# A change to a kernel

A Trainium2 kernel in Tile for eight cores. Each change is traced through the code before it is run; then its result is given, and at the end why.

## The inputs

From the reference program:

~~~python
kernel_name = 'mk_perceiver_d1_seqx_r2_6412f3'
~~~

The reference program's inputs, by name, type and shape, before any split over the cores:

~~~text
x: bfloat16 [1, 512, 1024]
ctx_512: bfloat16 [1, 8192, 256]
L0_xattn_Wq: bfloat16 [1024, 1024]
L0_xattn_Wkv_expand: bfloat16 [2048, 256]
L0_xattn_Wout: bfloat16 [1024, 1024]
L0_attn_w_gate: bfloat16 [5632, 1024]
L0_attn_norm_gate: bfloat16 [1024]
L0_attn_w_down: bfloat16 [1024, 2816]
L0_attn_norm_down: bfloat16 [2816]
L0_ffn_rms_weight: bfloat16 [1024]
L0_ffn_router_w: bfloat16 [1024, 8]
L0_ffn_w_gate: bfloat16 [8, 1024, 512]
L0_ffn_w_up: bfloat16 [8, 1024, 512]
L0_ffn_w_down: bfloat16 [8, 512, 1024]
L0_ffn_sw_gate: bfloat16 [1024, 512]
L0_ffn_sw_up: bfloat16 [1024, 512]
L0_ffn_sw_down: bfloat16 [512, 1024]
~~~

## The kernel

This version passes the check below.

~~~python
from concourse import mybir
import concourse.bass as bass
from concourse.masks import make_identity
BF = mybir.dt.bfloat16
F32 = mybir.dt.float32
I32 = mybir.dt.int32
ALU = mybir.AluOpType
ACT = mybir.ActivationFunctionType
AX = mybir.AxisListType
G = [list(range(8))]
MAGIC = 12582912.0
ALL = ("core_a", "core_b", "hbm")
CAP = 32
MAN = {mybir.EngineType.PE, mybir.EngineType.DVE, mybir.EngineType.Activation, mybir.EngineType.SP}
def input_shard_spec():
    return {
        "L0_xattn_Wq": (ALL, None),
        "L0_xattn_Wout": (ALL, None),
        "L0_attn_w_down": (None, ALL),
        "L0_attn_norm_down": (ALL,),
    }
def bcast(ap, p):
    return bass.AP(ap.tensor, ap.offset, [[0, p]] + [list(d) for d in ap.ap])
def kernel(tc, ins, outs):
    nc = tc.nc
    pid = nc.sync.partition_id()
    pid_a = nc.scalar.partition_id()
    V, A, T, PL = nc.vector, nc.scalar, nc.tensor, nc.gpsimd
    share = {
        "gn": ("gn", 1), "yb": ("gn", 1),
        "probs": ("R", 1), "yr": ("R", 1),
        "woT": ("W", 1), "xa": ("W", 1),
        "pT": ("J", 1),
        "xT": ("A", 1), "qnT": ("A", 1), "wab": ("WAB", 1), "wdab": ("WAB", 1), "swg": ("WAB", 1),
        "xt": ("xt", 1), "swd": ("xt", 1), "wqc": ("wqc", 1), "z2": ("wqc", 1), "wq": ("wq", 1), "zr": ("wq", 1), "junk": ("junk", 1), "x3": ("junk", 1), "er": ("A", 1), "sd": ("J", 1), "eb": ("gn", 1),
        "fe_g": ("eg", 1), "eg": ("eg", 1), "fe_u": ("eu", 1), "eu": ("eu", 1), "fe_d": ("ed", 1), "ed": ("ed", 1),
    }
    with tc.sbuf_pool(name="sb", bufs=1) as sb, tc.psum_pool(name="ps", bufs=1) as ps:
        def S(name, shape, dt=BF):
            tag, bufs = share.get(name, (name, 1))
            return sb.tile(shape, dt, name=name, tag=tag, bufs=bufs)
        def SB(name, shape, dt, tag, bufs=2):
            return sb.tile(shape, dt, name=name, tag=tag, bufs=bufs)
        def P(name, shape=None, dt=F32, tag="mm", bufs=5):
            return ps.tile(shape or [128, 512], dt, name=name, tag=tag, bufs=bufs)
        def PT(name, shape):
            return ps.tile(shape, BF, name=name, tag="tp", bufs=2)
        def exch(dst, src, pat, kind, stream=None):
            with tc.collective(replica_groups=G, shared_outs=[dst], sems=1, stream=stream) as cc:
                (r,) = cc.sems
                inc = cc.remote_dma_broadcast_einops(dst, src, remote_sem=r, **{kind: pat})
                cc.wait_inc(r, inc, acquire=[dst])
        def after(inst, dep):
            tc.add_manual_dep(
                inst.ins, dep.ins.name,
                mybir.DependencyInfo(mybir.DependencyClass.Sync, mybir.DependencyReason.DATA),
                reason="hold the load",
            )
        def load(out, in_, dep=None, eng=None):
            i = (eng or nc.sync).dma_start(out=out, in_=in_)
            if dep is not None:
                after(i, dep)
            return i
        lo, hi = slice(0, 64), slice(64, 128)
        halves = (lo, hi)
        region = tc.manual_schedule(engines=MAN)
        region.__enter__()
        zb = S("zb", [128, 512])
        V.memset(zb[:], 0.0)
        def warm(n):
            p = P("warm")
            for _ in range(n):
                T.matmul(p[:], lhsT=zb[:, :128], rhs=zb[:], start=True, stop=True)
        wq = S("wq", [128, 1024])
        load(wq[:], ins["L0_xattn_Wq"][:, :])
        xs = S("xs", [128, 512])
        for h in range(2):
            load(xs[halves[h], :], ins["x"][0][bass.ds(pid_a * 64, 64), 512 * h : 512 * h + 512], eng=nc.scalar)
        dum = S("dum", [1, 1], F32)
        A.activation(dum[:], zb[:1, :1], ACT.Exp)
        ctx = S("ctx", [128, 4, 256])
        load(ctx[:], ins["ctx_512"][0, 0:512, :].rearrange("(a p) f -> p a f", p=128))
        xt = S("xt", [128, 4, 1024])
        load(xt[:, 3, :], ins["x"][0][384:512, :])
        wkv = S("wkv", [128, 2, 256])
        load(wkv[:], ins["L0_xattn_Wkv_expand"].rearrange("(j r) f -> r j f", j=2)[bass.ds(pid * 128, 128), :, :])
        for i in (2, 1, 0):
            load(xt[:, i, :], ins["x"][0][128 * i : 128 * i + 128, :])
        wo = S("wo", [128, 1024])
        load(wo[:], ins["L0_xattn_Wout"][:, :])
        gn = S("gn", [128, 6, 1024])
        wg_in = ins["L0_attn_w_gate"]
        def load_gn(h, part, dep=None):
            r0 = pid * 352 + 2816 * h
            if part == 0:
                load(gn[:, 3 * h : 3 * h + 2, :], wg_in[bass.ds(r0, 256), :].rearrange("(a p) f -> p a f", p=128), dep)
            else:
                load(gn[:96, 3 * h + 2, :], wg_in[bass.ds(r0 + 256, 96), :], dep)
        identf = S("identf", [128, 128], F32)
        make_identity(nc, identf[:])
        ident = S("ident", [128, 128])
        V.tensor_copy(ident[:], identf[:])
        magic = S("magic", [128, 1], F32)
        PL.memset(magic[:], MAGIC)
        mhalf = S("mhalf", [128, 4], F32)
        PL.memset(mhalf[:], -0.5)
        phalf = S("phalf", [128, 4], F32)
        PL.memset(phalf[:], 0.5)
        def power(name, in_ap, n, e):
            o = S(name, [128, n], F32)
            PL.tensor_tensor(out=o[:], in0=in_ap, in1=e[:, :n], op=ALU.pow)
            return o
        def lnstats(name, src):
            st = S(name + "_st", [128, 12], F32)
            V.bn_stats(st[:, 0:6], src)
            V.tensor_copy(st[lo, 6:12], st[hi, 0:6])
            V.tensor_copy(st[hi, 6:12], st[lo, 0:6])
            mv = S(name + "_mv", [128, 2], F32)
            V.bn_aggr(mv[:], st[:])
            return mv
        def transpose_halves(name, src):
            pt = PT(name + "_p", [128, 4, 2, 64])
            for kk in range(4):
                T.transpose(pt[:, kk].rearrange("p h i -> p (h i)"), src[:, 128 * kk : 128 * kk + 128], ident[:])
            o = S(name, [128, 8, 64])
            V.tensor_copy(o[:].rearrange("p (h kk) i -> p kk h i", h=2), pt[:])
            return o
        zf = S("zf", [128, 128], F32)
        PL.memset(zf[:], 0.0)
        maskf = S("maskf", [128, 128], F32)
        PL.affine_select(out=maskf[:], in_=zf[:], pattern=[[-1, 128]], compare_op=ALU.is_ge, fill=-1e30, base=0, channel_multiplier=1)
        mask = S("mask", [128, 128])
        PL.tensor_copy(mask[:], maskf[:])
        onesf = S("onesf", [128, 128], F32)
        PL.memset(onesf[:], 1.0)
        ones = S("ones", [128, 128])
        PL.memset(ones[:], 1.0)
        trif = S("trif", [64, 64], F32)
        PL.affine_select(out=trif[:], in_=onesf[:64, :64], pattern=[[1, 64]], compare_op=ALU.is_gt, fill=0.0, base=0, channel_multiplier=-1)
        tri = S("tri", [64, 64])
        PL.tensor_copy(tri[:], trif[:])
        iota = S("iota", [128, CAP], F32)
        PL.iota(iota[:], pattern=[[1, CAP]], base=0, channel_multiplier=0, allow_small_or_imprecise_dtypes=True)
        mod16 = S("mod16", [128, 16], F32)
        V.tensor_reduce(out=mod16[:], in_=identf[:].rearrange("q (r p) -> q p r", p=16), axis=AX.X, op=ALU.add)
        sel = S("sel", [128, 4, 64])
        PL.memset(sel[:], 0.0)
        for t in range(4):
            PL.tensor_copy(sel[:, t, t::4], mod16[:])
        rsx = S("rsx", [64, 8, 1], F32)
        rsq = S("rsq", [128, 4, 1], F32)
        ln1_st = S("ln1_st", [128, 12], F32)
        mv1 = S("mv1", [128, 2], F32)
        v1 = S("v1", [128, 1], F32)
        warm(7)
        junk = S("junk", [128, 512])
        wqm = S("wqm", [128, 1], F32)
        V.tensor_reduce(out=wqm[:], in_=wq[:], axis=AX.X, op=ALU.add)
        wqc = S("wqc", [128, 1024])
        got_q = V.tensor_scalar(wqc[:], wq[:], 1024.0, wqm[:], op0=ALU.mult, op1=ALU.subtract)
        def evac2(dst, pt, n):
            i = V.tensor_copy(dst[:, : n // 2], pt[:, : n // 2])
            A.copy(dst[:, n // 2 :], pt[:, n // 2 :])
            return i
        U16 = mybir.dt.uint16
        ctxT = S("ctxT", [128, 2, 512])
        wqT = S("wqT", [128, 8, 128])
        wkvT = S("wkvT", [128, 2, 2, 128])
        xT = S("xT", [128, 4, 8, 128])
        qT = S("qT", [128, 512])
        kT = S("kT", [128, 512])
        vv = S("vv", [128, 4, 128])
        probs = S("probs", [128, 2, 4, 512])
        nmx = S("nmx", [128, 8], F32)
        nmb = S("nmb", [128, 8], F32)
        ssum = S("ssum", [128, 8], F32)
        rsum = S("rsum", [128, 8], F32)
        dia = S("dia", [128, 8, 128])
        pT = S("pT", [128, 2, 4, 512])
        wab = S("wab", [128, 6, 1024])
        po = P("po", tag="acc", bufs=1)
        pabs = P("pabs")
        st = {}
        def tr_ctx():
            pt = PT("ctxT_p", [128, 2, 512])
            for k in range(2):
                for a in range(4):
                    T.transpose(pt[:, k, 128 * a : 128 * a + 128], ctx[:, a, 128 * k : 128 * k + 128], ident[:])
            evac2(ctxT, pt, 2)
        marks = []
        def tr_rows(name, dst, src, full=False):
            pt = PT(name, [128, 8, 128])
            for k in range(8):
                T.transpose(pt[:, k, :], src[:, 128 * k : 128 * k + 128], ident[:])
            if full:
                V.tensor_copy(dst, pt[:])
            else:
                marks.append(evac2(dst, pt, 8))
        def tr_wkv():
            pt = PT("wkvT_p", [128, 2, 2, 128])
            for k in range(2):
                for j in range(2):
                    T.transpose(pt[:, k, j, :], wkv[:, j, 128 * k : 128 * k + 128], ident[:])
            V.tensor_copy(wkvT[:], pt[:])
        def tr_x(i):
            tr_rows(f"xT_p{i}", xT[:, i], xt[:, i, :], full=(i <= 1))
        def q_pe(i):
            st["q", i] = P(f"pq{i}", [128, 128])
            for k in range(8):
                T.matmul(st["q", i][:], lhsT=wqT[:, k, :], rhs=xT[:, i, k, :], start=(k == 0), stop=(k == 7))
        def q_ev(i):
            pq = st["q", i]
            V.tensor_copy(qT[:, 128 * i : 128 * i + 128], pq[:])
        def s_pe(i):
            n = 128 * (i + 1)
            for h in range(2):
                hp = halves[h]
                if i > 0:
                    st["bank", h] = P(f"s{h}{i}")
                p_s = st["bank", h] if i > 0 else st["bank", h][:, 256:384]
                T.matmul(p_s[:, :n], lhsT=qT[hp, 128 * i : n], rhs=kT[hp, 0:n], start=True, stop=False)
                T.matmul(p_s[:, n - 128 : n], lhsT=ident[:], rhs=mask[:], start=False, stop=True)
                st["s", i, h] = p_s
        def mx(i):
            n = 128 * (i + 1)
            for h in range(2):
                c = 2 * i + h
                V.tensor_reduce(out=nmx[:, c : c + 1], in_=st["s", i, h][:, :n], axis=AX.X, op=ALU.max, negate=True)
            if i == 3:
                V.tensor_copy(rsq[lo], rsx[:, 0::2])
                V.tensor_copy(rsq[hi], rsx[:, 1::2])
            V.tensor_scalar_mul(nmb[:, 2 * i : 2 * i + 2], nmx[:, 2 * i : 2 * i + 2], rsq[:, i, :])
        def ex(i):
            n = 128 * (i + 1)
            for h in range(2):
                c = 2 * i + h
                A.activation(probs[:, h, i, :n], st["s", i, h][:, :n], ACT.Exp, bias=nmb[:, c : c + 1], scale=rsq[:, i, :], accum_out=ssum[:, c : c + 1])
        def rc(i):
            V.reciprocal(rsum[:, 2 * i : 2 * i + 2], ssum[:, 2 * i : 2 * i + 2])
            for h in range(2):
                c = 2 * i + h
                V.tensor_scalar(dia[:, c, :], ident[:], rsum[:, c : c + 1], None, op0=ALU.mult)
        def tp_pe(i):
            for h in range(2):
                c = 2 * i + h
                if h == 0 or i > 1:
                    bank = P(f"pt{h}{i}")
                p_t = bank if i > 1 else bank[:, 256 * h : 256 * h + 256]
                for j in range(i + 1):
                    T.matmul(p_t[:, 128 * j : 128 * j + 128], lhsT=probs[:, h, i, 128 * j : 128 * j + 128], rhs=dia[:, c, :], start=True, stop=True)
                st["t", i, h] = p_t
        def ev_p(i):
            n = 128 * (i + 1)
            if i > 0:
                A.copy(pT[:, 0, i, :n], st["t", i, 0][:, :n])
            else:
                V.tensor_copy(pT[:, 0, i, :n], st["t", i, 0][:, :n])
            A.copy(pT[:, 1, i, :n], st["t", i, 1][:, :n])
        def p_v(i):
            for j in range(i + 1):
                for h in range(2):
                    T.matmul(po[halves[h], 128 * i : 128 * i + 128], lhsT=vv[:, j, 64 * h : 64 * h + 64], rhs=pT[:, h, i, 128 * j : 128 * j + 128], start=(j == 0), stop=(j == i))
        def abs_and(i):
            p = 96 if i % 3 == 2 else 128
            V.tensor_scalar(wab[:p, i, :].bitcast(U16), gn[:p, i, :].bitcast(U16), 0x7FFF, None, op0=ALU.bitwise_and)
        def abs_pe(i):
            p = 96 if i % 3 == 2 else 128
            for c in range(2):
                T.matmul(pabs[:], lhsT=ones[:p, :], rhs=wab[:p, i, 512 * c : 512 * c + 512], start=(i == 0 and c == 0), stop=(i == 5 and c == 1))
        tr_ctx()
        V.bn_stats(ln1_st[:, 0:6], xs[:])
        tr_rows("wqT_p", wqT, wqc)
        V.tensor_copy(ln1_st[lo, 6:12], ln1_st[hi, 0:6])
        V.tensor_copy(ln1_st[hi, 6:12], ln1_st[lo, 0:6])
        tr_x(3)
        V.bn_aggr(mv1[:], ln1_st[:])
        V.tensor_scalar(v1[:], mv1[:, 1:2], 1e-5, 64.0 * 2.0**20, op0=ALU.add, op1=ALU.mult)
        rs1 = power("rs1", v1[:], 1, mhalf)
        exch(rsx[:], rs1[:64], "R p f -> S p R f", "repeat")
        tr_wkv()
        for h in range(2):
            for part in range(2):
                if h + part == 0:
                    load_gn(h, part, marks[1])
        q_pe(3)
        q_ev(3)
        pk = P("pk")
        for k in range(2):
            T.matmul(pk[:], lhsT=wkvT[:, k, 0, :], rhs=ctxT[:, k, :], start=(k == 0), stop=(k == 1))
        A.copy(kT[:], pk[:])
        tr_x(2)
        for h in range(2):
            for part in range(2):
                if h + part > 0:
                    load_gn(h, part, marks[2])
        s_pe(3)
        mx(3)
        for j in (2, 5):
            PL.memset(gn[96:128, j, :], 0.0)
        woT_l = S("woT_l", [128, 8, 128])
        pt = PT("woT_p", [128, 8, 128])
        for k in range(8):
            T.transpose(pt[:, k, :], wo[:, 128 * k : 128 * k + 128], ident[:])
        A.copy(woT_l[:], pt[:])
        woT = S("woT", [128, 8, 8, 128])
        exch(woT[:], woT_l[:], "R p k o -> S p R k o", "repeat")
        ex(3)
        q_pe(2)
        q_ev(2)
        tr_x(1)
        s_pe(2)
        mx(2)
        pv = P("pv", [128, 4, 128])
        for a in range(4):
            for k in range(2):
                T.matmul(pv[:, a, :], lhsT=ctxT[:, k, 128 * a : 128 * a + 128], rhs=wkvT[:, k, 1, :], start=(k == 0), stop=(k == 1))
        A.copy(vv[:], pv[:])
        ex(2)
        q_pe(1)
        q_ev(1)
        rc(3)
        tr_x(0)
        s_pe(1)
        mx(1)
        tp_pe(3)
        q_pe(0)
        q_ev(0)
        warm(2)
        ev_p(3)
        ex(1)
        rc(2)
        s_pe(0)
        mx(0)
        ex(0)
        tp_pe(2)
        warm(1)
        abs_and(0)
        ev_p(2)
        abs_and(1)
        rc(1)
        p_v(3)
        abs_pe(0)
        tp_pe(1)
        abs_and(2)
        ev_p(1)
        abs_pe(1)
        rc(0)
        p_v(2)
        tp_pe(0)
        ev_p(0)
        abs_and(3)
        abs_pe(2)
        p_v(1)
        p_v(0)
        at = S("at", [128, 8, 64])
        V.tensor_copy(at[:], po[:].rearrange("p (s t) -> p s t", s=8))
        aT = S("aT", [128, 8, 64])
        exch(aT[:], at[:], "R p S t -> S p R t", "rearrange")
        for i in (4, 5):
            abs_and(i)
        for i in range(3, 6):
            abs_pe(i)
        wst = S("wst", [128, 1], F32)
        A.activation(junk[:, :512], pabs[:], ACT.Copy, accum_out=wst[:])
        wsta = S("wsta", [128, 8], F32)
        exch(wsta[:], wst[:], "R p f -> S p (R f)", "repeat")
        A.activation(dum[:], zb[:1, :1], ACT.Silu)
        def wmean(name, allsum, n):
            s = S(name + "_s", [128, 1], F32)
            V.tensor_reduce(out=s[:], in_=allsum[:], axis=AX.X, op=ALU.add)
            m = S(name + "_m", [128, 3], F32)
            V.tensor_scalar(m[:, 0:1], s[:], 1.0 / n, 1e-5, op0=ALU.mult, op1=ALU.max)
            V.reciprocal(m[:, 1:2], m[:, 0:1])
            V.tensor_scalar_mul(m[:, 2:3], m[:, 0:1], -1.0)
            return m
        def tern_clip(w, m):
            return V.tensor_scalar(w, w, m[:, 2:3], m[:, 0:1], op0=ALU.max, op1=ALU.min)
        def tern_round(w, m):
            V.tensor_scalar(w, w, m[:, 1:2], 192.0, op0=ALU.mult, op1=ALU.add)
        wmg = wmean("wmg", wsta, 5632 * 1024)
        gnA, gnB = gn[:, :, 0:512], gn[:, :, 512:1024]
        region.__exit__(None, None, None)
        region = tc.manual_schedule(engines=MAN | {mybir.EngineType.Pool})
        region.__enter__()
        x2 = S("x2", [128, 512], F32)
        py = P("py", tag="acc", bufs=1)
        for k in range(8):
            for h in range(2):
                got_at = T.matmul(py[halves[h], :], lhsT=aT[:, k, :], rhs=woT[:, 4 * h : 4 * h + 4, k, :], start=(k == 0), stop=(k == 7))
        V.tensor_add(x2[:], py[:], xs[:])
        ngb = S("ngb", [128, 512])
        for h in range(2):
            load(ngb[halves[h], :], bcast(ins["L0_attn_norm_gate"][512 * h : 512 * h + 512], 64), got_q)
        wdn = S("wdn", [128, 8, 352])
        wdab = S("wdab", [128, 8, 352])
        load(wdn[:], ins["L0_attn_w_down"].rearrange("(a p) f -> p a f", p=128), got_at)
        ndb = S("ndb", [128, 352])
        load(ndb[:], bcast(ins["L0_attn_norm_down"][:], 128), got_at)
        rwb = S("rwb", [128, 512])
        for h in range(2):
            load(rwb[halves[h], :], bcast(ins["L0_ffn_rms_weight"][512 * h : 512 * h + 512], 64), got_at)
        rtw = S("rtw", [128, 8, 8])
        load(rtw[:], ins["L0_ffn_router_w"].rearrange("(a p) e -> p a e", p=128), got_at)
        eg = S("eg", [128, 8, 512])
        load(eg[:], ins["L0_ffn_w_gate"][bass.ds(pid, 1)].rearrange("o (a p) f -> p (o a) f", p=128), got_at)
        mv2 = lnstats("ln2", x2[:])
        v2 = S("v2", [128, 1], F32)
        PL.tensor_scalar(v2[:], mv2[:, 1:2], 1.0 + 1e-8, 1e-13, op0=ALU.mult, op1=ALU.add)
        sq2 = power("sq2", v2[:], 1, phalf)
        fl2 = S("fl2", [128, 1], F32)
        PL.tensor_scalar(fl2[:], sq2[:], 1e-5, 0.0, op0=ALU.mult, op1=ALU.add)
        c2 = power("c2", v2[:], 1, mhalf)
        z2 = S("z2", [128, 512], F32)
        V.scalar_tensor_tensor(out=z2[:], in0=x2[:], scalar=mv2[:, 0:1], in1=ngb[:], op0=ALU.subtract, op1=ALU.mult)
        am2 = S("am2", [128, 2], F32)
        V.tensor_reduce(out=am2[:, 0:1], in_=z2[:], axis=AX.X, op=ALU.max, apply_absolute_value=True)
        V.tensor_copy(am2[lo, 1:2], am2[hi, 0:1])
        V.tensor_copy(am2[hi, 1:2], am2[lo, 0:1])
        am2m = S("am2m", [128, 1], F32)
        V.tensor_max(am2m[:], am2[:, 0:1], am2[:, 1:2])
        a2 = S("a2", [128, 1], F32)
        V.tensor_scalar(a2[:], am2m[:], fl2[:], 1.0 / 127.0, op0=ALU.max, op1=ALU.mult)
        sc2 = S("sc2", [128, 1], F32)
        V.reciprocal(sc2[:], a2[:])
        zr = S("zr", [128, 512], F32)
        V.tensor_scalar(zr[:], z2[:], sc2[:], MAGIC, op0=ALU.mult, op1=ALU.add)
        qn = S("qn", [128, 512])
        V.tensor_scalar_sub(qn[:], zr[:], MAGIC)
        qnT_l = transpose_halves("qnT_l", qn)
        qnT = S("qnT", [128, 8, 8, 64])
        exch(qnT[:], qnT_l[:], "R p k t -> S p k R t", "repeat")
        wsd = S("wsd", [128, 1], F32)
        A.activation(wdab[:], wdn[:], ACT.Abs, accum_out=wsd[:])
        warm(5)
        dq1 = S("dq1", [64, 1], F32)
        V.tensor_mul(dq1[:], a2[:64], c2[:64])
        tern_clip(gnA, wmg)
        pwd = P("pwd", [128, 1])
        T.matmul(pwd[:], lhsT=onesf[:], rhs=wsd[:], start=True, stop=True)
        wsd2 = S("wsd2", [128, 1], F32)
        A.copy(wsd2[:], pwd[:])
        wsda = S("wsda", [128, 8], F32)
        exch(wsda[:], wsd2[:], "R p f -> S p (R f)", "repeat")
        pdq = P("pdq", [16, 4])
        for t in range(4):
            T.matmul(pdq[:, t : t + 1], lhsT=identf[:64, t:64:4], rhs=dq1[:], start=True, stop=True)
        tern_round(gnA, wmg)
        dq16 = S("dq16", [16, 4], F32)
        V.tensor_copy(dq16[:], pdq[:])
        dqx = S("dqx", [128, 4], F32)
        exch(dqx[:], dq16[:], "R p t -> S (R p) t", "repeat")
        got_b = tern_clip(gnB, wmg)
        tern_round(gnB, wmg)
        gT = S("gT", [128, 8, 2, 352])
        def gate_T(k):
            pt = PT(f"gT_p{k}", [128, 2, 352])
            for h in range(2):
                for j in range(3):
                    n = 128 if j < 2 else 96
                    T.transpose(pt[:, h, 128 * j : 128 * j + n], gn[:n, 3 * h + j, 128 * k : 128 * k + 128], ident[:n, :n])
            if k in (5, 7):
                V.tensor_scalar_add(gT[:, k, :, :], pt[:], -192.0)
            else:
                A.activation(gT[:, k, :, :], pt[:], ACT.Copy, bias=-192.0)
        for k in range(8):
            gate_T(k)
        wmd = wmean("wmd", wsda, 2816 * 1024)
        tern_clip(wdn[:], wmd)
        tern_round(wdn[:], wmd)
        dqa = S("dqa", [128, 4], F32)
        hw = S("hw", [128, 4, 352], F32)
        fst = S("fst", [128, 4, 2], F32)
        fsa = S("fsa", [128, 4, 8, 2], F32)
        s3 = S("s3", [128, 4], F32)
        dq3 = S("dq3", [128, 4], F32)
        hqT = S("hqT", [128, 4, 3, 128])
        hq = S("hq", [128, 4, 352])
        yb = S("yb", [128, 4, 1024])
        yr = S("yr", [128, 4, 1024])
        marks.clear()
        dT = S("dT", [128, 3, 1024])
        def down_T(j):
            n = 128 if j < 2 else 96
            pt = PT(f"dT_p{j}", [128, 1024])
            for a in range(8):
                T.transpose(pt[:n, 128 * a : 128 * a + 128], wdn[:, a, 128 * j : 128 * j + n], ident[:])
            if j == 1:
                V.tensor_scalar_add(dT[:n, j, :], pt[:n, :], -192.0)
            else:
                A.activation(dT[:n, j, :], pt[:n, :], ACT.Copy, bias=-192.0)
        def ffn1(t):
            pg = P(f"pg{t}", [128, 352])
            pu = P(f"pu{t}", [128, 352])
            for k in range(8):
                l = qnT[:, k, :, :].rearrange("p r t -> p (r t)")[:, t::4]
                mm = T.matmul(pg[:], lhsT=l, rhs=gT[:, k, 0, :], start=(k == 0), stop=(k == 7))
                if k == 0:
                    marks.append(mm)
                T.matmul(pu[:], lhsT=l, rhs=gT[:, k, 1, :], start=(k == 0), stop=(k == 7))
            return pg, pu
        def post1(t, pg, pu):
            sg = SB(f"sg{t}", [128, 352], F32, "sg")
            A.activation(sg[:], pg[:], ACT.Silu, scale=dqa[:, t : t + 1])
            hh = SB(f"hh{t}", [128, 352], F32, "hh")
            V.scalar_tensor_tensor(out=hh[:], in0=pu[:], scalar=dqa[:, t : t + 1], in1=sg[:], op0=ALU.mult, op1=ALU.mult)
            jk = SB(f"jk{t}", [128, 352], BF, "jk")
            A.activation(jk[:], hh[:], ACT.Square, accum_out=fst[:, t, 0:1])
            V.tensor_mul(hw[:, t, :], hh[:], ndb[:])
            V.tensor_reduce(out=fst[:, t, 1:2], in_=hw[:, t, :], axis=AX.X, op=ALU.max, apply_absolute_value=True)
        def send_stats(t0, t1):
            exch(fsa[:, t0:t1], fst[:, t0:t1], "R p t f -> S p t R f", "repeat")
        def stats_a(t0, t1):
            n = t1 - t0
            ssq = S(f"ssq{t0}", [128, n], F32)
            V.tensor_reduce(out=ssq[:], in_=fsa[:, t0:t1, :, 0], axis=AX.X, op=ALU.add)
            v3 = S(f"v3{t0}", [128, n], F32)
            V.tensor_scalar(v3[:], ssq[:], 1.0 / 2816, 1e-8, op0=ALU.mult, op1=ALU.add)
            st["r3", t0] = power(f"r3{t0}", v3[:], n, mhalf)
            st["v3", t0] = v3
            amx = S(f"amx{t0}", [128, n], F32)
            V.tensor_reduce(out=amx[:], in_=fsa[:, t0:t1, :, 1], axis=AX.X, op=ALU.max)
            st["amx", t0] = amx
        def stats_b(t0, t1):
            n = t1 - t0
            v3, r3, amx = st["v3", t0], st["r3", t0], st["amx", t0]
            sq3 = S(f"sq3{t0}", [128, n], F32)
            V.scalar_tensor_tensor(out=sq3[:], in0=v3[:], scalar=1e-5 / 127.0, in1=r3[:], op0=ALU.mult, op1=ALU.mult)
            a3 = S(f"a3{t0}", [128, n], F32)
            V.scalar_tensor_tensor(out=a3[:], in0=amx[:], scalar=1.0 / 127.0, in1=sq3[:], op0=ALU.mult, op1=ALU.max)
            V.reciprocal(s3[:, t0:t1], a3[:])
            V.scalar_tensor_tensor(out=dq3[:, t0:t1], in0=a3[:], scalar=wmd[:, 0:1], in1=r3[:], op0=ALU.mult, op1=ALU.mult)
        def quant(t, on_act):
            hr = SB(f"hr{t}", [128, 352], F32, "hr")
            if on_act:
                A.activation(hr[:], hw[:, t, :], ACT.Identity, scale=s3[:, t : t + 1], bias=magic[:])
            else:
                V.tensor_scalar(hr[:], hw[:, t, :], s3[:, t : t + 1], MAGIC, op0=ALU.mult, op1=ALU.add)
            return V.tensor_scalar_sub(hq[:, t, :], hr[:], MAGIC)
        def tr_h(t):
            pt = PT(f"hq_p{t}", [128, 3, 128])
            for j in range(3):
                n = 128 if j < 2 else 96
                T.transpose(pt[:n, j, :], hq[:, t, 128 * j : 128 * j + n], ident[:])
            st["h", t] = pt
        def ev_h(t):
            pt = st["h", t]
            A.copy(hqT[:, t, 0:2, :], pt[:, 0:2, :])
            V.tensor_copy(hqT[:96, t, 2, :], pt[:96, 2, :])
        def ffn2(t):
            for hf in range(2):
                pd = P(f"pd{t}{hf}")
                for j in range(3):
                    n = 128 if j < 2 else 96
                    T.matmul(pd[:], lhsT=hqT[:n, t, j, :], rhs=dT[:n, j, 512 * hf : 512 * hf + 512], start=(j == 0), stop=(j == 2))
                o = yb[:, t, 512 * hf : 512 * hf + 512]
                if hf == 0:
                    A.mul(o, pd[:], dq3[:, t : t + 1])
                else:
                    V.tensor_scalar_mul(o, pd[:], dq3[:, t : t + 1])
        def send_y(t0, t1):
            exch(yr[:, t0:t1], yb[:, t0:t1], "R (S p) t f -> S (R p) t f", "rearrange")
        p0 = ffn1(0)
        V.tensor_scalar_mul(dqa[:], dqx[:], wmg[:, 0:1])
        post1(0, *p0)
        for j in range(3):
            down_T(j)
        p1 = ffn1(1)
        post1(1, *p1)
        send_stats(0, 2)
        p2 = ffn1(2)
        post1(2, *p2)
        stats_a(0, 2)
        send_stats(2, 3)
        p3 = ffn1(3)
        warm(6)
        stats_b(0, 2)
        post1(3, *p3)
        send_stats(3, 4)
        quant(0, True)
        quant(1, True)
        tr_h(0)
        tr_h(1)
        stats_a(2, 3)
        ev_h(0)
        ev_h(1)
        stats_b(2, 3)
        got_q2 = quant(2, False)
        ffn2(0)
        tr_h(2)
        ev_h(2)
        ffn2(1)
        send_y(0, 2)
        stats_a(3, 4)
        stats_b(3, 4)
        quant(3, False)
        ffn2(2)
        tr_h(3)
        ev_h(3)
        ffn2(3)
        send_y(2, 4)
        eu = S("eu", [128, 8, 512])
        euv = ins["L0_ffn_w_up"][bass.ds(pid, 1)].rearrange("o (a p) f -> p (o a) f", p=128)
        edv = ins["L0_ffn_w_down"][bass.ds(pid, 1)].rearrange("o (a p) f -> p (o a) f", p=128)
        load(eu[:], euv, got_b)
        ed = S("ed", [128, 4, 1024])
        load(ed[:], edv, got_b)
        swg = S("swg", [128, 8, 512])
        load(swg[:], ins["L0_ffn_sw_gate"].rearrange("(a p) f -> p a f", p=128), got_b)
        swu = S("swu", [128, 8, 512])
        load(swu[:], ins["L0_ffn_sw_up"].rearrange("(a p) f -> p a f", p=128), got_q2)
        x3 = S("x3", [128, 512], F32)
        pz = P("pz", tag="acc", bufs=1)
        for t in range(4):
            for h in range(2):
                T.matmul(pz[halves[h], :], lhsT=sel[:, t, :], rhs=yr[:, t, 512 * h : 512 * h + 512], start=(t == 0), stop=(t == 3))
        got_x3 = V.tensor_add(x3[:], pz[:], x2[:])
        warm(7)
        swd = S("swd", [128, 4, 1024])
        load(swd[:], ins["L0_ffn_sw_down"].rearrange("(a p) f -> p a f", p=128), got_x3)
        mv3 = lnstats("ln3", x3[:])
        v4 = S("v4", [128, 1], F32)
        PL.tensor_scalar(v4[:], mv3[:, 1:2], 1.0 + 1e-6, 1e-11, op0=ALU.mult, op1=ALU.add)
        c3 = power("c3", v4[:], 1, mhalf)
        z3 = S("z3", [128, 512])
        V.scalar_tensor_tensor(out=z3[:], in0=x3[:], scalar=mv3[:, 0:1], in1=rwb[:], op0=ALU.subtract, op1=ALU.mult)
        hT = transpose_halves("hT", z3)
        hn = S("hn", [128, 512])
        V.tensor_scalar_mul(hn[:], z3[:], c3[:])
        plg = P("plg", [128, 8])
        for k in range(8):
            for h in range(2):
                T.matmul(plg[halves[h], :], lhsT=hT[:, k, :], rhs=rtw[:, k, :], start=(k == 0), stop=(k == 7))
        lg = S("lg", [128, 8], F32)
        V.tensor_scalar_mul(lg[:], plg[:], c3[:])
        l8 = S("l8", [128, 8], F32)
        V.max(l8[:], lg[:])
        mk = S("mk", [128, 8])
        V.tensor_scalar(mk[:], lg[:], l8[:, 1:2], None, op0=ALU.is_ge)
        prk = P("prk", [128, 8])
        for h in range(2):
            T.matmul(prk[halves[h], :], lhsT=tri[:], rhs=mk[:64, :], start=True, stop=True)
        rk = S("rk", [128, 8], F32)
        V.scalar_tensor_tensor(out=rk[:], in0=mk[:], scalar=-1000.0, in1=prk[:], op0=ALU.mult, op1=ALU.add)
        V.tensor_scalar_add(rk[:], rk[:], 1000.0)
        pm_ = S("pmat", [128, 8, CAP])
        V.tensor_tensor(
            out=pm_[:],
            in0=iota[:].unsqueeze(1).to_broadcast([128, 8, CAP]),
            in1=rk[:].unsqueeze(2).to_broadcast([128, 8, CAP]),
            op=ALU.is_equal,
        )
        sd = S("sd", [128, 8, 8, CAP])
        for kp in range(4):
            pdsp = P(f"pdsp{kp}", [128, 2, 8, CAP])
            for kk in range(2):
                k = 2 * kp + kk
                h, c = k // 4, k % 4
                T.matmul(pdsp[:, kk], lhsT=hn[halves[h], 128 * c : 128 * c + 128], rhs=pm_[halves[h], :, :], start=True, stop=True)
            o = sd[:, :, 2 * kp : 2 * kp + 2, :].rearrange("p e k s -> p k e s")
            if kp % 2 == 0:
                V.tensor_copy(o, pdsp[:])
            else:
                A.copy(o, pdsp[:])
        rd = S("rd", [128, 8, 8, CAP])
        exch(rd[:], sd[:], "R p S k s -> S p R k s", "rearrange")
        def gu_pe(name, wg, wu):
            p = P(name)
            for k in range(8):
                T.matmul(p[lo, :], lhsT=hT[:, k, :], rhs=wg[:, k, :], start=(k == 0), stop=(k == 7))
                T.matmul(p[hi, :], lhsT=hT[:, k, :], rhs=wu[:, k, :], start=(k == 0), stop=(k == 7))
            return p
        def gu_act(name, p):
            g = SB(name + "g", [64, 512], F32, "lgu_g", 1)
            A.activation(g[:], p[lo, :], ACT.Silu, scale=c3[:64])
            hh = SB(name + "h", [64, 512], BF, "lgu_h", 1)
            V.scalar_tensor_tensor(out=hh[:], in0=p[hi, :], scalar=c3[64:128], in1=g[:], op0=ALU.mult, op1=ALU.mult)
            return hh
        def local_down(name, hh, wd):
            pt = PT(name + "_p", [128, 4, 64])
            for f in range(4):
                T.transpose(pt[:, f, :], hh[:, 128 * f : 128 * f + 128], ident[:64, :64])
            hhT = SB(name + "T", [128, 4, 64], BF, "lgu_T", 1)
            V.tensor_copy(hhT[:], pt[:])
            p = P(name)
            for f in range(4):
                for h in range(2):
                    T.matmul(p[halves[h], :], lhsT=hhT[:, f, :], rhs=wd[:, f, 512 * h : 512 * h + 512], start=(f == 0), stop=(f == 3))
            return p
        psh = gu_pe("psh", swg, swu)
        dl = S("dl", [128, 1], F32)
        V.tensor_sub(dl[:], l8[:, 0:1], l8[:, 1:2])
        th = S("th", [128, 1], F32)
        A.activation(th[:], dl[:], ACT.Tanh, scale=0.5)
        w1 = S("w1", [128, 1], F32)
        V.tensor_scalar(w1[:], th[:], 0.5, 0.5, op0=ALU.mult, op1=ALU.add)
        w2 = S("w2", [128, 1], F32)
        V.tensor_scalar(w2[:], th[:], -0.5, 0.5, op0=ALU.mult, op1=ALU.add)
        wa = S("wa", [128, 8], F32)
        V.tensor_scalar(wa[:], lg[:], l8[:, 0:1], w1[:], op0=ALU.is_equal, op1=ALU.mult)
        wb = S("wb", [128, 8], F32)
        V.tensor_scalar(wb[:], lg[:], l8[:, 1:2], w2[:], op0=ALU.is_equal, op1=ALU.mult)
        V.tensor_add(wa[:], wa[:], wb[:])
        pw = S("pw", [64, 8, CAP])
        V.tensor_tensor(out=pw[:], in0=pm_[:64], in1=wa[:64].unsqueeze(2).to_broadcast([64, 8, CAP]), op=ALU.mult)
        wov = S("wov", [128, 8], F32)
        V.scalar_tensor_tensor(out=wov[:], in0=rk[:], scalar=CAP - 0.5, in1=wa[:], op0=ALU.is_gt, op1=ALU.mult)
        ovc = S("ovc", [64, 1], F32)
        V.tensor_reduce(out=ovc[:], in_=wov[:64], axis=AX.X, op=ALU.max)
        V.tensor_scalar(ovc[:], ovc[:], 0.0, None, op0=ALU.is_gt)
        shh = gu_act("psh", psh)
        he = S("he", [128, 4, 8 * CAP])
        x4 = S("x4", [128, 512], F32)
        for f in range(4):
            pe_ = P(f"pe{f}", [128, 2, 8 * CAP])
            for k in range(8):
                T.matmul(pe_[:, 0, :], lhsT=eg[:, k, 128 * f : 128 * f + 128], rhs=rd[:, :, k, :], start=(k == 0), stop=(k == 7))
            for k in range(8):
                T.matmul(pe_[:, 1, :], lhsT=eu[:, k, 128 * f : 128 * f + 128], rhs=rd[:, :, k, :], start=(k == 0), stop=(k == 7))
            sg = SB(f"esg{f}", [128, 8 * CAP], BF, "esg")
            A.activation(sg[:], pe_[:, 0, :], ACT.Silu)
            V.tensor_mul(he[:, f, :], pe_[:, 1, :], sg[:])
            if f == 1:
                ptw = PT("ptw", [128, 2, 64])
                for a in range(2):
                    T.transpose(ptw[:, a, :], pw[:].rearrange("p e s -> p (e s)")[:, a::2], ident[:64, :64])
                pwT = S("pwT", [128, 2, 64])
                V.tensor_copy(pwT[:], ptw[:])
                pov = P("pov", [1, 1])
                T.matmul(pov[:], lhsT=ovc[:], rhs=onesf[:64, 0:1], start=True, stop=True)
                ovi = S("ovi", [1, 1], I32)
                V.tensor_copy(ovi[:], pov[:])
        eb = S("eb", [128, 2, 2, 512])
        er = S("er", [128, 2, 2, 512])
        for hf in range(2):
            cs = slice(512 * hf, 512 * hf + 512)
            for a in range(2):
                pd = P(f"md{a}{hf}")
                for f in range(4):
                    T.matmul(pd[:], lhsT=he[:, f, a::2], rhs=ed[:, f, cs], start=(f == 0), stop=(f == 3))
                if a == 0:
                    A.copy(eb[:, hf, a, :], pd[:])
                else:
                    V.tensor_copy(eb[:, hf, a, :], pd[:])
            exch(er[:, hf], eb[:, hf], "R (S p) a d -> S (R p) a d", "rearrange")
        psd = local_down("psd", shh, swd)
        V.tensor_add(x4[:], psd[:], x3[:])
        n_over = nc.values_load(ovi[:1, :1], min_val=0, max_val=64)
        with tc.If(n_over > 0, name="over"):
            for e in range(8):
                feg = S("fe_g", [128, 8, 512])
                load(feg[:], ins["L0_ffn_w_gate"][e].rearrange("(a p) f -> p a f", p=128))
                feu = S("fe_u", [128, 8, 512])
                load(feu[:], ins["L0_ffn_w_up"][e].rearrange("(a p) f -> p a f", p=128))
                fed = S("fe_d", [128, 4, 1024])
                load(fed[:], ins["L0_ffn_w_down"][e].rearrange("(a p) f -> p a f", p=128))
                fh = gu_act(f"fgu{e}", gu_pe(f"fgu{e}", feg, feu))
                pf = local_down(f"fdn{e}", fh, fed)
                V.scalar_tensor_tensor(out=x4[:], in0=pf[:], scalar=wov[:, e : e + 1], in1=x4[:], op0=ALU.mult, op1=ALU.add)
        pc = P("pc", tag="acc", bufs=1)
        xo = S("xo", [128, 512])
        xa = S("xa", [128, 8, 512])
        for h in range(2):
            for a in range(2):
                T.matmul(pc[halves[h], :], lhsT=pwT[:, a, :], rhs=er[:, h, a, :], start=(a == 0), stop=(a == 1))
            V.tensor_add(xo[halves[h]], pc[halves[h]], x4[halves[h]])
            exch(xa[halves[h]], xo[halves[h]], "R p f -> S p R f", "repeat")
            load(outs[0][0][:, 512 * h : 512 * h + 512].rearrange("(r p) f -> p r f", p=64), xa[halves[h]], eng=nc.sync if h == 0 else nc.scalar)
        region.__exit__(None, None, None)
~~~

## The check

Each version is built for the chip and then run in the instruction-level simulator with its race detector on. The run must end, and the outputs must be finite and agree with the reference within bounds. A version can fail by a data race, a semaphore race, a deadlock, NaN or inf, wrong values, a read of memory that it has not written, or a refusal by the build. The simulator fills memory that was never written with NaN and refuses most reads of bytes that still belong to an earlier tile. Tile gives a tile its slot at its first write; tiles of one tag take their slots in the order in which the code first writes them, while other ready work may be reordered; a deadlock over slots is found when the kernel is built.

## Change 1, to the kernel above

~~~diff
--- before.py
+++ after.py
@@ -30,8 +30,8 @@
         "gn": ("gn", 1), "yb": ("gn", 1),
         "probs": ("R", 1), "yr": ("R", 1),
         "woT": ("W", 1), "xa": ("W", 1),
-        "pT": ("J", 1),
-        "xT": ("A", 1), "qnT": ("A", 1), "wab": ("WAB", 1), "wdab": ("WAB", 1), "swg": ("WAB", 1),
+        "pT": ("J", 1), "zf": ("hn", 1), "maskf": ("z3", 1),
+        "xT": ("A", 1), "qx": ("A", 1), "wab": ("WAB", 1), "wdab": ("WAB", 1), "swg": ("WAB", 1),
         "xt": ("xt", 1), "swd": ("xt", 1), "wqc": ("wqc", 1), "z2": ("wqc", 1), "wq": ("wq", 1), "zr": ("wq", 1), "junk": ("junk", 1), "x3": ("junk", 1), "er": ("A", 1), "sd": ("J", 1), "eb": ("gn", 1),
         "fe_g": ("eg", 1), "eg": ("eg", 1), "fe_u": ("eu", 1), "eu": ("eu", 1), "fe_d": ("ed", 1), "ed": ("ed", 1),
     }
@@ -81,6 +81,7 @@
         ctx = S("ctx", [128, 4, 256])
         load(ctx[:], ins["ctx_512"][0, 0:512, :].rearrange("(a p) f -> p a f", p=128))
         xt = S("xt", [128, 4, 1024])
+        ngb = S("ngb", [128, 512])
         load(xt[:, 3, :], ins["x"][0][384:512, :])
         wkv = S("wkv", [128, 2, 256])
         load(wkv[:], ins["L0_xattn_Wkv_expand"].rearrange("(j r) f -> r j f", j=2)[bass.ds(pid * 128, 128), :, :])
@@ -143,6 +144,11 @@
         PL.iota(iota[:], pattern=[[1, CAP]], base=0, channel_multiplier=0, allow_small_or_imprecise_dtypes=True)
         mod16 = S("mod16", [128, 16], F32)
         V.tensor_reduce(out=mod16[:], in_=identf[:].rearrange("q (r p) -> q p r", p=16), axis=AX.X, op=ALU.add)
+        mine8 = S("mine8", [128, 8], F32)
+        V.tensor_reduce(out=mine8[:], in_=identf[:].rearrange("q (r p) -> q r p", p=16), axis=AX.X, op=ALU.add)
+        rep4 = S("rep4", [64, 4, 128], F32)
+        for t in range(4):
+            PL.tensor_copy(rep4[:, t, :].rearrange("i (r j) -> i r j", r=8), identf[:64, t:64:4].unsqueeze(1).to_broadcast([64, 8, 16]))
         sel = S("sel", [128, 4, 64])
         PL.memset(sel[:], 0.0)
         for t in range(4):
@@ -158,6 +164,8 @@
         V.tensor_reduce(out=wqm[:], in_=wq[:], axis=AX.X, op=ALU.add)
         wqc = S("wqc", [128, 1024])
         got_q = V.tensor_scalar(wqc[:], wq[:], 1024.0, wqm[:], op0=ALU.mult, op1=ALU.subtract)
+        for h in range(2):
+            load(ngb[halves[h], :], bcast(ins["L0_attn_norm_gate"][512 * h : 512 * h + 512], 64), got_q)
         def evac2(dst, pt, n):
             i = V.tensor_copy(dst[:, : n // 2], pt[:, : n // 2])
             A.copy(dst[:, n // 2 :], pt[:, n // 2 :])
@@ -210,7 +218,7 @@
                 T.matmul(st["q", i][:], lhsT=wqT[:, k, :], rhs=xT[:, i, k, :], start=(k == 0), stop=(k == 7))
         def q_ev(i):
             pq = st["q", i]
-            V.tensor_copy(qT[:, 128 * i : 128 * i + 128], pq[:])
+            return V.tensor_copy(qT[:, 128 * i : 128 * i + 128], pq[:])
         def s_pe(i):
             n = 128 * (i + 1)
             for h in range(2):
@@ -317,7 +325,17 @@
         A.copy(vv[:], pv[:])
         ex(2)
         q_pe(1)
-        q_ev(1)
+        hold = q_ev(1)
+        wdn = S("wdn", [128, 8, 352])
+        wdab = S("wdab", [128, 8, 352])
+        load(wdn[:], ins["L0_attn_w_down"].rearrange("(a p) f -> p a f", p=128), hold)
+        ndb = S("ndb", [128, 352])
+        load(ndb[:], bcast(ins["L0_attn_norm_down"][:], 128), hold)
+        rwb = S("rwb", [128, 512])
+        for h in range(2):
+            load(rwb[halves[h], :], bcast(ins["L0_ffn_rms_weight"][512 * h : 512 * h + 512], 64), hold)
+        rtw = S("rtw", [128, 8, 8])
+        load(rtw[:], ins["L0_ffn_router_w"].rearrange("(a p) e -> p a e", p=128), hold)
         rc(3)
         tr_x(0)
         s_pe(1)
@@ -353,7 +371,9 @@
         p_v(1)
         p_v(0)
         at = S("at", [128, 8, 64])
-        V.tensor_copy(at[:], po[:].rearrange("p (s t) -> p s t", s=8))
+        got_at = V.tensor_copy(at[:], po[:].rearrange("p (s t) -> p s t", s=8))
+        eg = S("eg", [128, 8, 512])
+        load(eg[:], ins["L0_ffn_w_gate"][bass.ds(pid, 1)].rearrange("o (a p) f -> p (o a) f", p=128), got_at)
         aT = S("aT", [128, 8, 64])
         exch(aT[:], at[:], "R p S t -> S p R t", "rearrange")
         for i in (4, 5):
@@ -367,7 +387,7 @@
         A.activation(dum[:], zb[:1, :1], ACT.Silu)
         def wmean(name, allsum, n):
             s = S(name + "_s", [128, 1], F32)
-            V.tensor_reduce(out=s[:], in_=allsum[:], axis=AX.X, op=ALU.add)
+            V.tensor_reduce(out=s[:], in_=allsum, axis=AX.X, op=ALU.add)
             m = S(name + "_m", [128, 3], F32)
             V.tensor_scalar(m[:, 0:1], s[:], 1.0 / n, 1e-5, op0=ALU.mult, op1=ALU.max)
             V.reciprocal(m[:, 1:2], m[:, 0:1])
@@ -376,8 +396,7 @@
         def tern_clip(w, m):
             return V.tensor_scalar(w, w, m[:, 2:3], m[:, 0:1], op0=ALU.max, op1=ALU.min)
         def tern_round(w, m):
-            V.tensor_scalar(w, w, m[:, 1:2], 192.0, op0=ALU.mult, op1=ALU.add)
-        wmg = wmean("wmg", wsta, 5632 * 1024)
+            return V.tensor_scalar(w, w, m[:, 1:2], 192.0, op0=ALU.mult, op1=ALU.add)
         gnA, gnB = gn[:, :, 0:512], gn[:, :, 512:1024]
         region.__exit__(None, None, None)
         region = tc.manual_schedule(engines=MAN | {mybir.EngineType.Pool})
@@ -386,23 +405,18 @@
         py = P("py", tag="acc", bufs=1)
         for k in range(8):
             for h in range(2):
-                got_at = T.matmul(py[halves[h], :], lhsT=aT[:, k, :], rhs=woT[:, 4 * h : 4 * h + 4, k, :], start=(k == 0), stop=(k == 7))
-        V.tensor_add(x2[:], py[:], xs[:])
-        ngb = S("ngb", [128, 512])
-        for h in range(2):
-            load(ngb[halves[h], :], bcast(ins["L0_attn_norm_gate"][512 * h : 512 * h + 512], 64), got_q)
-        wdn = S("wdn", [128, 8, 352])
-        wdab = S("wdab", [128, 8, 352])
-        load(wdn[:], ins["L0_attn_w_down"].rearrange("(a p) f -> p a f", p=128), got_at)
-        ndb = S("ndb", [128, 352])
-        load(ndb[:], bcast(ins["L0_attn_norm_down"][:], 128), got_at)
-        rwb = S("rwb", [128, 512])
-        for h in range(2):
-            load(rwb[halves[h], :], bcast(ins["L0_ffn_rms_weight"][512 * h : 512 * h + 512], 64), got_at)
-        rtw = S("rtw", [128, 8, 8])
-        load(rtw[:], ins["L0_ffn_router_w"].rearrange("(a p) e -> p a e", p=128), got_at)
-        eg = S("eg", [128, 8, 512])
-        load(eg[:], ins["L0_ffn_w_gate"][bass.ds(pid, 1)].rearrange("o (a p) f -> p (o a) f", p=128), got_at)
+                T.matmul(py[halves[h], :], lhsT=aT[:, k, :], rhs=woT[:, 4 * h : 4 * h + 4, k, :], start=(k == 0), stop=(k == 7))
+        got_x2 = V.tensor_add(x2[:], py[:], xs[:])
+        eu = S("eu", [128, 8, 512])
+        load(eu[:], ins["L0_ffn_w_up"][bass.ds(pid, 1)].rearrange("o (a p) f -> p (o a) f", p=128), got_x2)
+        ql = S("ql", [128, 9, 64])
+        qlf = ql[:, 8, 0:16].bitcast(F32)
+        wsd = S("wsd", [128, 1], F32)
+        A.activation(wdab[:], wdn[:], ACT.Abs, accum_out=wsd[:])
+        V.memset(ql[:, 8, :], 0.0)
+        pwd = P("pwd", [128, 1])
+        T.matmul(pwd[:], lhsT=onesf[:], rhs=wsd[:], start=True, stop=True)
+        A.copy(qlf[:, 4:5], pwd[:])
         mv2 = lnstats("ln2", x2[:])
         v2 = S("v2", [128, 1], F32)
         PL.tensor_scalar(v2[:], mv2[:, 1:2], 1.0 + 1e-8, 1e-13, op0=ALU.mult, op1=ALU.add)
@@ -426,48 +440,53 @@
         V.tensor_scalar(zr[:], z2[:], sc2[:], MAGIC, op0=ALU.mult, op1=ALU.add)
         qn = S("qn", [128, 512])
         V.tensor_scalar_sub(qn[:], zr[:], MAGIC)
-        qnT_l = transpose_halves("qnT_l", qn)
-        qnT = S("qnT", [128, 8, 8, 64])
-        exch(qnT[:], qnT_l[:], "R p k t -> S p k R t", "repeat")
-        wsd = S("wsd", [128, 1], F32)
-        A.activation(wdab[:], wdn[:], ACT.Abs, accum_out=wsd[:])
-        warm(5)
         dq1 = S("dq1", [64, 1], F32)
         V.tensor_mul(dq1[:], a2[:64], c2[:64])
+        pqt = PT("qnT_p", [128, 4, 2, 64])
+        for kk in range(4):
+            T.transpose(pqt[:, kk].rearrange("p h i -> p (h i)"), qn[:, 128 * kk : 128 * kk + 128], ident[:])
+        pdq = P("pdq", [128, 4])
+        for t in range(4):
+            T.matmul(pdq[:, t : t + 1], lhsT=rep4[:, t, :], rhs=dq1[:], start=True, stop=True)
+        wmg = wmean("wmg", wsta[:], 5632 * 1024)
+        mkw = S("mkw", [128, 8], F32)
+        V.tensor_scalar_mul(mkw[:], mine8[:], wmg[:, 0:1])
+        V.tensor_copy(ql[:, 0:8, :].rearrange("p (h kk) i -> p kk h i", h=2), pqt[:])
+        V.tensor_copy(qlf[:, 0:4], pdq[:])
+        qx = S("qx", [128, 9, 8, 64])
+        qxf = qx[:, 8, :, 0:16].bitcast(F32)
+        exch(qx[:], ql[:], "R p k t -> S p k R t", "repeat")
+        warm(8)
         tern_clip(gnA, wmg)
-        pwd = P("pwd", [128, 1])
-        T.matmul(pwd[:], lhsT=onesf[:], rhs=wsd[:], start=True, stop=True)
-        wsd2 = S("wsd2", [128, 1], F32)
-        A.copy(wsd2[:], pwd[:])
-        wsda = S("wsda", [128, 8], F32)
-        exch(wsda[:], wsd2[:], "R p f -> S p (R f)", "repeat")
-        pdq = P("pdq", [16, 4])
-        for t in range(4):
-            T.matmul(pdq[:, t : t + 1], lhsT=identf[:64, t:64:4], rhs=dq1[:], start=True, stop=True)
-        tern_round(gnA, wmg)
-        dq16 = S("dq16", [16, 4], F32)
-        V.tensor_copy(dq16[:], pdq[:])
-        dqx = S("dqx", [128, 4], F32)
-        exch(dqx[:], dq16[:], "R p t -> S (R p) t", "repeat")
-        got_b = tern_clip(gnB, wmg)
+        got_b = tern_round(gnA, wmg)
+        ed = S("ed", [128, 4, 1024])
+        load(ed[:], ins["L0_ffn_w_down"][bass.ds(pid, 1)].rearrange("o (a p) f -> p (o a) f", p=128), got_b)
+        swg = S("swg", [128, 8, 512])
+        load(swg[:], ins["L0_ffn_sw_gate"].rearrange("(a p) f -> p a f", p=128), got_b)
+        swu = S("swu", [128, 8, 512])
+        load(swu[:], ins["L0_ffn_sw_up"].rearrange("(a p) f -> p a f", p=128), got_b)
+        tern_clip(gnB, wmg)
         tern_round(gnB, wmg)
         gT = S("gT", [128, 8, 2, 352])
         def gate_T(k):
-            pt = PT(f"gT_p{k}", [128, 2, 352])
+            pt = PT(f"gT_p{k}", [128, 2, 352]) if k % 2 == 0 else P(f"gT_p{k}", [128, 2, 352], BF)
             for h in range(2):
                 for j in range(3):
                     n = 128 if j < 2 else 96
                     T.transpose(pt[:, h, 128 * j : 128 * j + n], gn[:n, 3 * h + j, 128 * k : 128 * k + 128], ident[:n, :n])
-            if k in (5, 7):
+            if k in (2, 4, 6):
                 V.tensor_scalar_add(gT[:, k, :, :], pt[:], -192.0)
             else:
                 A.activation(gT[:, k, :, :], pt[:], ACT.Copy, bias=-192.0)
         for k in range(8):
             gate_T(k)
-        wmd = wmean("wmd", wsda, 2816 * 1024)
+        dqm = S("dqm", [128, 4, 8], F32)
+        V.tensor_tensor(out=dqm[:], in0=qxf[:, :, 0:4].rearrange("p r t -> p t r"), in1=mkw[:].unsqueeze(1).to_broadcast([128, 4, 8]), op=ALU.mult)
+        dqa = S("dqa", [128, 4], F32)
+        V.tensor_reduce(out=dqa[:], in_=dqm[:], axis=AX.X, op=ALU.add)
+        wmd = wmean("wmd", qxf[:, :, 4], 2816 * 1024)
         tern_clip(wdn[:], wmd)
         tern_round(wdn[:], wmd)
-        dqa = S("dqa", [128, 4], F32)
         hw = S("hw", [128, 4, 352], F32)
         fst = S("fst", [128, 4, 2], F32)
         fsa = S("fsa", [128, 4, 8, 2], F32)
@@ -492,7 +511,7 @@
             pg = P(f"pg{t}", [128, 352])
             pu = P(f"pu{t}", [128, 352])
             for k in range(8):
-                l = qnT[:, k, :, :].rearrange("p r t -> p (r t)")[:, t::4]
+                l = qx[:, k, :, :].rearrange("p r t -> p (r t)")[:, t::4]
                 mm = T.matmul(pg[:], lhsT=l, rhs=gT[:, k, 0, :], start=(k == 0), stop=(k == 7))
                 if k == 0:
                     marks.append(mm)
@@ -560,54 +579,40 @@
         def send_y(t0, t1):
             exch(yr[:, t0:t1], yb[:, t0:t1], "R (S p) t f -> S (R p) t f", "rearrange")
         p0 = ffn1(0)
-        V.tensor_scalar_mul(dqa[:], dqx[:], wmg[:, 0:1])
         post1(0, *p0)
-        for j in range(3):
-            down_T(j)
         p1 = ffn1(1)
         post1(1, *p1)
         send_stats(0, 2)
         p2 = ffn1(2)
         post1(2, *p2)
+        down_T(0)
+        p3 = ffn1(3)
         stats_a(0, 2)
-        send_stats(2, 3)
-        p3 = ffn1(3)
-        warm(6)
+        down_T(2)
+        down_T(1)
         stats_b(0, 2)
+        quant(0, True)
         post1(3, *p3)
-        send_stats(3, 4)
-        quant(0, True)
+        send_stats(2, 4)
         quant(1, True)
         tr_h(0)
+        ev_h(0)
+        ffn2(0)
         tr_h(1)
-        stats_a(2, 3)
-        ev_h(0)
         ev_h(1)
-        stats_b(2, 3)
-        got_q2 = quant(2, False)
-        ffn2(0)
+        ffn2(1)
+        stats_a(2, 4)
+        send_y(0, 2)
+        stats_b(2, 4)
+        quant(2, False)
+        quant(3, True)
         tr_h(2)
         ev_h(2)
-        ffn2(1)
-        send_y(0, 2)
-        stats_a(3, 4)
-        stats_b(3, 4)
-        quant(3, False)
         ffn2(2)
         tr_h(3)
         ev_h(3)
         ffn2(3)
         send_y(2, 4)
-        eu = S("eu", [128, 8, 512])
-        euv = ins["L0_ffn_w_up"][bass.ds(pid, 1)].rearrange("o (a p) f -> p (o a) f", p=128)
-        edv = ins["L0_ffn_w_down"][bass.ds(pid, 1)].rearrange("o (a p) f -> p (o a) f", p=128)
-        load(eu[:], euv, got_b)
-        ed = S("ed", [128, 4, 1024])
-        load(ed[:], edv, got_b)
-        swg = S("swg", [128, 8, 512])
-        load(swg[:], ins["L0_ffn_sw_gate"].rearrange("(a p) f -> p a f", p=128), got_b)
-        swu = S("swu", [128, 8, 512])
-        load(swu[:], ins["L0_ffn_sw_up"].rearrange("(a p) f -> p a f", p=128), got_q2)
         x3 = S("x3", [128, 512], F32)
         pz = P("pz", tag="acc", bufs=1)
         for t in range(4):
~~~

### Trace

1. Hunks in order.
 - `share`: `zf` joins tag `hn`, `maskf` joins `z3`, and `qx` replaces `qnT` in tag `A`.
 - The `ngb` tile and load move early. New `mine8` (DVE) and `rep4` (Pool).
 - `q_ev` returns its instruction; `hold` gates the moved `wdn`, `ndb`, `rwb`, `rtw` loads. `eg` moves behind `got_at`, now the `at` copy.
 - `wmean` takes an AP; `wmg` is computed later; `eu` moves behind `got_x2`.
 - New `ql` [128,9,64] and `qx` [128,9,8,64] carry codes, dq and the weight sum in one exchange. Three exchanges become one.
 - `ed`, `swg`, `swu` move behind `got_b`. Odd `gate_T` banks use tag `mm`.
 - `dqm`, `dqa`, `wmd` read row 8 of `qx`. The FFN order changes, and stats go in two sends instead of three.

2. Tags. `zf` (512 B) is last read by `affine_select`, and `maskf` by the copy to `mask`. `hn` and `z3` (1024 B each) are first written after the FFN. Tag `A` runs `xT`, `qx`, `er` in first-write order; `xT` is last read by `q_pe(0)`, long before the exchange. Tag `WAB` runs `wab`, `wdab`, `swg`. The `S("wdab")` call now precedes the first `abs_and`, but the slot goes by first write, and the `Abs` activation still comes after every `abs_pe`. No order inverts.

3. Does SBUF still fit? Bytes per partition:
 - `zb` through `gn` without `ngb`, with tags `wq`, `xt` and `gn` at their maxima: 29696.
 - identities, `magic`, `mhalf`, `phalf`: 804.
 - `hn` and `z3` slots, masks, `ones`, `tri`, `iota`, `mod16`, `mine8`, `rep4` 2048, `sel`: 6240.
 - `junk` and `wqc` tags: 4096. `ctxT`, `wqT`, `wkvT`, `A` 9216, `qT`, `kT`, `vv`: 17408.
 - `R`, `J`, `dia`, `WAB`, `W`, `woT_l`: 49152. `at` through `rtw`, with `ngb`: 12608.
 - `eg`, `eu`, `ed`, `swu`: 32768. `ql`, `qn`, `gT`, `hw`, `hqT`, `hq`, `dT`: 31104.
 - `sg`, `hh`, `jk`, `hr`: 9856. The tail from `hT` to `xo`: 16128.
 - small statistics: about 1300.

 The sum is about 211160. The Trainium skill's SBUF page gives roughly 208 KiB, 212992, after the scratch. Rounding some fifty small tiles up to 32 B adds about 1290, giving about 212450. That is tight, but still under. Without the two new shares it would be 1024 more and over, so the shares carry this fit.

4. Who writes row 8 of `ql`? `V.memset(ql[:, 8, :], 0.0)` covers all 64 elements. `A.copy(qlf[:, 4:5], pwd[:])` then writes word 4, and `V.tensor_copy(qlf[:, 0:4], pdq[:])` words 0 to 3. Rows 0-7 come from `pqt`, 4x2x64 values. The memset and the ACT copy are on different engines over overlapping bytes of one tile, so Tile orders them. `exch(qx[:], ql[:], ...)` comes after all four writers in the code. No byte goes out unwritten.

5. Are the bitcasts legal? `ql[:, 8, 0:16]` starts at byte 1024 and gives 8 fp32 words. `qx[:, 8, :, 0:16]` starts at byte 8192 with a row step of 128 B and gives [128,8,8]. Both are 4-byte aligned with a contiguous last dimension. The halves of an fp32 word travel as bf16, and some low halves may look like NaN; a same-dtype DMA copies bytes. Whether a checker looks at DMA values is not shown. Compute reads only the fp32 view, and `ffn1` reads rows k = 0..7.

6. dq arithmetic. `rep4[i,t,16r+j] = identf[i,t+4j]`, so `pdq[16r+j,t] = dq1[4j+t]` for every r. After the exchange `qxf[q,R,t]` is core R's `dq1[4(q%16)+t]`. `mine8[q,r]` is 1 exactly at r = q//16. Hence `dqa[q,t]` is core q//16's value times `wmg[:, 0:1]`. Check q=0, t=0: core 0, token 0. q=37, t=2: core 2, token 22. q=127, t=3: core 7, token 63. The old `"R p t -> S (R p) t"` layout gives the same, and `l[..., t::4]` puts token 4q+t on row q. Exact match.

7. `wmd`: `pwd` holds the core's total on every partition through `onesf`. `qxf[:, :, 4]` is [128,8], one total per core, reduced into [128,1] and divided by 2816*1024. This equals the old `wsda` sum. `rep4` and `dq1` are both fp32 with K=64, M=128 and N=1, output in one bank; Pool touches only SBUF for `rep4`.

8. PSUM. An odd `gT_p` takes 2x352x2 = 1408 B, one bank of tag `mm`. The pools use 5+2+1 = 8 banks. Before `ffn1(0)` the `mm` sequence is `pwd`, `pdq`, warm, g1, g3, g5, g7. ACT empties k = 0,1,3,5,7 and DVE k = 2,4,6, each in queue order. `pg0` to `pg2` reuse warm, g1, g3, g5, g7. `pu2` needs `pg0` released by `sg0`, on ACT in `post1(0)`, which waits only for `pg0` and `dqa`. `dqa` stands on DVE before `post1(0)`. The later `pg*` and `pd*` writes use start=True.

9. Can the new FFN order cycle? PE: ffn1(2), down_T(0), ffn1(3), down_T(2), down_T(1), tr_h(0), ffn2(0), tr_h(1). ACT: post1(2), dT0, dT2, hr0, post1(3), hr1, ev_h. DVE: post1(2), stats_a(0,2), dT1, stats_b, hq0, post1(3), hq1. `dT_p1` needs `dT_p0`'s bank, freed on ACT before `hr0`. `hr0` needs `s3` from `stats_b`, which needs `fsa[:, 0:2]`, sent after post1(1). `stats_a(2,4)` comes after ffn2(1) on DVE, and its data come from `send_stats(2,4)` after post1(3). Every edge points backward in code order.

10. Moved loads. On SP, `ngb` waits for `got_q`, which needs `wq`, loaded first. `hold` needs `xt[:,1]`, loaded earlier. `got_at`, `got_x2` and `got_b` need nothing issued later on SP. `swg` also waits for `wdab`'s `Abs` write. The removed `got_q2` gate on `swu` guarded no shared slot, since `swu` has its own tag. `tern_clip(wdn[:])` still follows the `Abs` read of `wdn`, and `yb` still waits for the `gn` transposes.

11. Names. `wmg` is made before `mkw` and both `tern_clip` calls. `euv`, `edv`, `dqx`, `wsda` and `qnT` have no remaining reader. `stats_a`/`stats_b` keys for t0 = 0 and 2 are written before they are read.

12. Weighing: no fault was found. The riskiest new access is the fp32 view of row 8 in the bf16 exchange, closed by the memset and the two `qlf` writes ahead of `exch(qx[:], ql[:], ...)`. The thin SBUF margin and fp32 halves travelling as bf16 leave some doubt. The forecast is that the version passes.

Verdict before the run: it passes the check (chance of passing: 80 in 100).

### Result

The version produced NaN or inf.

~~~text
concourse.bass_interp.WorkerFailure: Worker process crashed during simulation: 2 (exit code 1), 6 (exit code 1)
Worker 2 raised bass_rust.NonfiniteError: ql_553 has 16 nan elements, 0.021701388888888888%
(The other workers' errors are in this exception's `raised`, and on stderr.)
~~~

## Trying a fix

Worker 2's message counts 16 nan elements in `ql_553`; 16 of 128x9x64 is the printed 0.0217 percent, so the whole bf16 tile is judged. `ql = S("ql", [128, 9, 64])` makes `exch(qx[:], ql[:], ...)` read row 8 as bf16 although `qlf` holds fp32 words there. An arbitrary low half can have a NaN bit pattern. Each `dq1` word stands on 8 partitions through `rep4`, so two such words likely give the 16; a `pwd` half would likely give 128. Worker 6's text is not shown. The repair here sends the fp32 words as fp32. With both tiles fp32, each code pair has a small integer's bf16 in its high half and is finite, so the single exchange stays. Codes are written and read through bf16 views.

~~~diff
--- before.py
+++ after.py
@@ -410,6 +410,6 @@
         eu = S("eu", [128, 8, 512])
         load(eu[:], ins["L0_ffn_w_up"][bass.ds(pid, 1)].rearrange("o (a p) f -> p (o a) f", p=128), got_x2)
-        ql = S("ql", [128, 9, 64])
-        qlf = ql[:, 8, 0:16].bitcast(F32)
+        ql = S("ql", [128, 9, 32], F32)
+        qlf = ql[:, 8, :]
         wsd = S("wsd", [128, 1], F32)
         A.activation(wdab[:], wdn[:], ACT.Abs, accum_out=wsd[:])
@@ -452,8 +452,8 @@
         mkw = S("mkw", [128, 8], F32)
         V.tensor_scalar_mul(mkw[:], mine8[:], wmg[:, 0:1])
-        V.tensor_copy(ql[:, 0:8, :].rearrange("p (h kk) i -> p kk h i", h=2), pqt[:])
+        V.tensor_copy(ql[:, 0:8, :].bitcast(BF).rearrange("p (h kk) i -> p kk h i", h=2), pqt[:])
         V.tensor_copy(qlf[:, 0:4], pdq[:])
-        qx = S("qx", [128, 9, 8, 64])
-        qxf = qx[:, 8, :, 0:16].bitcast(F32)
+        qx = S("qx", [128, 9, 8, 32], F32)
+        qxf = qx[:, 8, :, :]
         exch(qx[:], ql[:], "R p k t -> S p k R t", "repeat")
         warm(8)
@@ -512,5 +512,5 @@
             pu = P(f"pu{t}", [128, 352])
             for k in range(8):
-                l = qx[:, k, :, :].rearrange("p r t -> p (r t)")[:, t::4]
+                l = qx[:, k, :, :].bitcast(BF).rearrange("p r t -> p (r t)")[:, t::4]
                 mm = T.matmul(pg[:], lhsT=l, rhs=gT[:, k, 0, :], start=(k == 0), stop=(k == 7))
                 if k == 0:
~~~

Every fp32 word sent is finite: row 8 holds real values and zeros, and each code pair takes its exponent from an integer of at most 127 in bf16. Sizes stay 1152 and 9216 bytes, and the 128-byte runs and the order of accesses stay. `ffn1` sees the same 512 bf16 columns. The new risks are the narrowing `bitcast` on three-dimensional views and a second fault that the early NaN hid in the reordered FFN; neither seems likely. Chance of passing: 86 in 100.

The patched version passed the check.

The run confirms that fp32 tiles with bf16 views for the codes pass, and that no later fault was hidden. Both ends hold the same bytes as before, so the patch quiets the finiteness check rather than curing data; it was not run on a chip. It gives up nothing of the change: one exchange still carries codes, `dq1` values and weight sum. Which words were NaN as bf16 stays likely, and no hunk was tested alone.

## Why change 1 failed

The rule that decides the case comes from the check and its message: the part of a tile that an exchange like this one reads under a dtype must be finite in that dtype, even where the exchange only moves bytes. A low half is NaN as bf16 when bits 7 to 14 of the word are all ones and the seven below are not all zero.

Before the change these words travelled in fp32 tiles of their own, `dq16` and `wsd2`, and the bf16 tile `qnT_l` held only codes.

Only the simulator's finiteness check objects: the copy casts nothing, and the receiver reads the words through `qxf` as fp32, so the NaN patterns would do no harm on a chip.

The trace in hindsight. Step 5 met the cause and let it go: "some low halves may look like NaN; a same-dtype DMA copies bytes. Whether a checker looks at DMA values is not shown." It assumed that harmless bytes cannot fail. The check lists "NaN or inf" among the ways a version fails, and the exchange names `ql[:]` with its bf16 dtype.

The odds were countable. If the low halves are taken as random, one is NaN about once in 256, and 8 cores hold 8·64 = 512 `dq1` values, so about two were to be expected. Two of eight workers crashed.

Step 4 closed on "No byte goes out unwritten", which is true but answers only the unwritten-memory question. Step 12 named this very access as the riskiest and then closed it by those writes, which do nothing about the dtype. The failing run got through the build, so the space sum of step 3 did not decide it. The layout in step 6 is unchanged in the patched version.

To carry over. When a change packs fp32 words into a bf16 tile to share one transfer, check the dtype under which the transfer reads the tile: the low halves of finite words can be bf16 NaN, and a finiteness check will stop on them although the bytes are right.
